# Attention layer: the scalar and vector engines' share of the next head pair's Q/K/V projections, rescheduled against the softmax steps

A Trainium2 kernel in raw Bass, reviewed for correctness before it was run.

## The reference

~~~python
import numpy as np
import jax
import jax.numpy as jnp
def _softmax(x, axis=-1):
    return jax.nn.softmax(x, axis=axis)
def _gelu(x):
    return jax.nn.gelu(x, approximate=True)
def _silu(x):
    return jax.nn.silu(x)
def _sigmoid(x):
    return jax.nn.sigmoid(x)
def _layernorm(x, axis=-1, eps=1e-05):
    m = jnp.mean(x, axis=axis, keepdims=True)
    v = jnp.var(x, axis=axis, keepdims=True)
    return (x - m) / jnp.sqrt(v + eps)
def _scatter_add(tgt, idx, src, axis=0):
    return tgt.at[idx].add(src)
def _segment_sum(src, seg, n):
    return jax.ops.segment_sum(src, seg, n)
kernel_name = 'mk_seq_preln_d2_jaxref_r4_36dde3'
def setup_inputs(seed: int=0):
    np.random.seed(seed)
    _w = jnp.asarray
    def _L0_attn_setup():
        import jax, jax.numpy as jnp
        import numpy as np
        from jax import lax
        D_MODEL = 256
        N_HEADS = 16
        D_HEAD = 64
        INNER = N_HEADS * D_HEAD
        EPS = 1e-12
        def _delta_net(x, Wq, Wk, Wv, Wbeta, b_beta, Wout):
            B, T, _ = x.shape
            H, D = (N_HEADS, D_HEAD)
            Q = (x @ Wq).reshape(B, T, H, D)
            K = (x @ Wk).reshape(B, T, H, D)
            V = (x @ Wv).reshape(B, T, H, D)
            beta = jax.nn.sigmoid(x @ Wbeta + b_beta)
            K = K / jnp.maximum(jnp.linalg.norm(K, axis=-1, keepdims=True), EPS)
            xs = (jnp.moveaxis(Q, 1, 0), jnp.moveaxis(K, 1, 0), jnp.moveaxis(V, 1, 0), jnp.moveaxis(beta, 1, 0))
            def step(W, inp):
                q_t, k_t, v_t, b_t = inp
                pred = jnp.einsum('bhij,bhj->bhi', W, k_t)
                err = v_t - pred
                W_new = W + b_t[..., None, None] * jnp.einsum('bhi,bhj->bhij', err, k_t)
                o_t = jnp.einsum('bhij,bhj->bhi', W_new, q_t)
                return (W_new, o_t)
            W0 = jnp.zeros((B, H, D, D), dtype=x.dtype)
            _, O = lax.scan(step, W0, xs)
            out = jnp.moveaxis(O, 0, 1).reshape(B, T, H * D)
            return out @ Wout
        key = jax.random.key(seed)
        ks = jax.random.split(key, 7)
        B, T = (4, 512)
        s = 1.0 / np.sqrt(D_MODEL)
        return {'x': jax.random.normal(ks[0], (B, T, D_MODEL), dtype=jnp.float32), 'Wq': jax.random.normal(ks[1], (D_MODEL, INNER), dtype=jnp.float32) * s, 'Wk': jax.random.normal(ks[2], (D_MODEL, INNER), dtype=jnp.float32) * s, 'Wv': jax.random.normal(ks[3], (D_MODEL, INNER), dtype=jnp.float32) * s, 'Wbeta': jax.random.normal(ks[4], (D_MODEL, N_HEADS), dtype=jnp.float32) * s, 'b_beta': jax.random.normal(ks[5], (N_HEADS,), dtype=jnp.float32) * 0.01, 'Wout': jax.random.normal(ks[6], (INNER, D_MODEL), dtype=jnp.float32) * (1.0 / np.sqrt(INNER))}
    _L0_attn_in = _L0_attn_setup()
    def _L0_ffn_setup():
        import jax, jax.numpy as jnp
        import numpy as np
        N_EXPERTS = 8
        CAP_FACTOR = 1.25
        BATCH, SEQ, DMODEL, DFF = (4, 512, 256, 1024)
        key = jax.random.key(seed)
        k0, k1, k2, k3 = jax.random.split(key, 4)
        x = jax.random.normal(k0, (BATCH, SEQ, DMODEL), dtype=jnp.float32)
        Wr = jax.random.normal(k1, (DMODEL, N_EXPERTS), dtype=jnp.float32) * 0.02
        W1 = jax.random.normal(k2, (N_EXPERTS, DMODEL, DFF), dtype=jnp.float32) * 0.02
        W2 = jax.random.normal(k3, (N_EXPERTS, DFF, DMODEL), dtype=jnp.float32) * 0.02
        return {'x': x, 'Wr': Wr, 'W1': W1, 'W2': W2}
    _L0_ffn_in = _L0_ffn_setup()
    def _L1_attn_setup():
        import jax, jax.numpy as jnp
        import numpy as np
        B, S, D = (2, 512, 256)
        H, P = (16, 64)
        NUM_OUT = 256
        key = jax.random.key(seed)
        ks = jax.random.split(key, 9)
        sc = 0.05
        return {'x': jax.random.normal(ks[0], (B, S, D), jnp.float32), 'q_w': jax.random.normal(ks[1], (H, P, D), jnp.float32) * sc, 'q_b': jax.random.normal(ks[2], (H, 1, P), jnp.float32) * sc, 'k_w': jax.random.normal(ks[3], (H, P, D), jnp.float32) * sc, 'k_b': jax.random.normal(ks[4], (H, 1, P), jnp.float32) * sc, 'v_w': jax.random.normal(ks[5], (H, P, D), jnp.float32) * sc, 'v_b': jax.random.normal(ks[6], (H, 1, P), jnp.float32) * sc, 'l_w': jax.random.normal(ks[7], (NUM_OUT, P * H), jnp.float32) * sc, 'l_b': jax.random.normal(ks[8], (1, NUM_OUT), jnp.float32) * sc}
    _L1_attn_in = _L1_attn_setup()
    def _L1_ffn_setup():
        import jax, jax.numpy as jnp
        import numpy as np
        NUM_EXPERTS = 8
        CAPACITY = 160
        key = jax.random.key(seed)
        ks = jax.random.split(key, 5)
        D, E, F = (256, NUM_EXPERTS, 1024)
        inputs = jax.random.normal(ks[0], (2, 512, D), dtype=jnp.float32)
        gate_w = jax.random.normal(ks[1], (D, E), dtype=jnp.float32) * 0.02
        gate_b = jnp.zeros((E,), dtype=jnp.float32)
        w1 = jax.random.normal(ks[2], (E, D, F), dtype=jnp.float32) * 0.02
        b1 = jnp.zeros((E, F), dtype=jnp.float32)
        w2 = jax.random.normal(ks[3], (E, F, D), dtype=jnp.float32) * 0.02
        b2 = jnp.zeros((E, D), dtype=jnp.float32)
        return {'inputs': inputs, 'gate_w': gate_w, 'gate_b': gate_b, 'w1': w1, 'b1': b1, 'w2': w2, 'b2': b2}
    _L1_ffn_in = _L1_ffn_setup()
    _d = {'L0_attn_x': _L0_attn_in['x'], 'L0_attn_Wq': _L0_attn_in['Wq'], 'L0_attn_Wk': _L0_attn_in['Wk'], 'L0_attn_Wv': _L0_attn_in['Wv'], 'L0_attn_Wbeta': _L0_attn_in['Wbeta'], 'L0_attn_b_beta': _L0_attn_in['b_beta'], 'L0_attn_Wout': _L0_attn_in['Wout'], 'L0_ffn_Wr': _L0_ffn_in['Wr'], 'L0_ffn_W1': _L0_ffn_in['W1'], 'L0_ffn_W2': _L0_ffn_in['W2'], 'L1_attn_q_w': _L1_attn_in['q_w'], 'L1_attn_q_b': _L1_attn_in['q_b'], 'L1_attn_k_w': _L1_attn_in['k_w'], 'L1_attn_k_b': _L1_attn_in['k_b'], 'L1_attn_v_w': _L1_attn_in['v_w'], 'L1_attn_v_b': _L1_attn_in['v_b'], 'L1_attn_l_w': _L1_attn_in['l_w'], 'L1_attn_l_b': _L1_attn_in['l_b'], 'L1_ffn_gate_w': _L1_ffn_in['gate_w'], 'L1_ffn_gate_b': _L1_ffn_in['gate_b'], 'L1_ffn_w1': _L1_ffn_in['w1'], 'L1_ffn_b1': _L1_ffn_in['b1'], 'L1_ffn_w2': _L1_ffn_in['w2'], 'L1_ffn_b2': _L1_ffn_in['b2']}
    _x0 = _d['L0_attn_x']
    _d['L0_attn_x'] = jax.random.normal(jax.random.fold_in(jax.random.key(seed), 1), (4, 1024, 256), dtype=_x0.dtype)
    del _x0
    return _d
def reference(L0_attn_x, L0_attn_Wq, L0_attn_Wk, L0_attn_Wv, L0_attn_Wbeta, L0_attn_b_beta, L0_attn_Wout, L0_ffn_Wr, L0_ffn_W1, L0_ffn_W2, L1_attn_q_w, L1_attn_q_b, L1_attn_k_w, L1_attn_k_b, L1_attn_v_w, L1_attn_v_b, L1_attn_l_w, L1_attn_l_b, L1_ffn_gate_w, L1_ffn_gate_b, L1_ffn_w1, L1_ffn_b1, L1_ffn_w2, L1_ffn_b2):
    def _L0_attn_ref(x, Wq, Wk, Wv, Wbeta, b_beta, Wout):
        import jax, jax.numpy as jnp
        import numpy as np
        from jax import lax
        D_MODEL = 256
        N_HEADS = 16
        D_HEAD = 64
        INNER = N_HEADS * D_HEAD
        EPS = 1e-12
        def _delta_net(x, Wq, Wk, Wv, Wbeta, b_beta, Wout):
            B, T, _ = x.shape
            H, D = (N_HEADS, D_HEAD)
            Q = (x @ Wq).reshape(B, T, H, D)
            K = (x @ Wk).reshape(B, T, H, D)
            V = (x @ Wv).reshape(B, T, H, D)
            beta = jax.nn.sigmoid(x @ Wbeta + b_beta)
            K = K / jnp.maximum(jnp.linalg.norm(K, axis=-1, keepdims=True), EPS)
            xs = (jnp.moveaxis(Q, 1, 0), jnp.moveaxis(K, 1, 0), jnp.moveaxis(V, 1, 0), jnp.moveaxis(beta, 1, 0))
            def step(W, inp):
                q_t, k_t, v_t, b_t = inp
                pred = jnp.einsum('bhij,bhj->bhi', W, k_t)
                err = v_t - pred
                W_new = W + b_t[..., None, None] * jnp.einsum('bhi,bhj->bhij', err, k_t)
                o_t = jnp.einsum('bhij,bhj->bhi', W_new, q_t)
                return (W_new, o_t)
            W0 = jnp.zeros((B, H, D, D), dtype=x.dtype)
            _, O = lax.scan(step, W0, xs)
            out = jnp.moveaxis(O, 0, 1).reshape(B, T, H * D)
            return out @ Wout
        return _delta_net(x, Wq, Wk, Wv, Wbeta, b_beta, Wout)
    def _L0_ffn_ref(x, Wr, W1, W2):
        import jax, jax.numpy as jnp
        import numpy as np
        N_EXPERTS = 8
        CAP_FACTOR = 1.25
        BATCH, SEQ, DMODEL, DFF = (4, 512, 256, 1024)
        B, S, D = x.shape
        E = W1.shape[0]
        cap = int(CAP_FACTOR * B * S / E)
        t = x.reshape(-1, D)
        probs = jax.nn.softmax(t @ Wr, axis=-1)
        idx = jnp.argmax(probs, axis=-1)
        pmax = jnp.max(probs, axis=-1)
        onehot = jax.nn.one_hot(idx, E, dtype=jnp.int32)
        pos = jnp.sum(jnp.cumsum(onehot, axis=0) * onehot, axis=-1) - 1
        kept = pos < cap
        flat = idx * cap + jnp.minimum(pos, cap - 1)
        disp = jnp.zeros((E * cap, D), t.dtype).at[flat].add(t * kept[:, None].astype(t.dtype))
        ein = disp.reshape(E, cap, D)
        h = jax.nn.relu(jnp.einsum('ecd,edf->ecf', ein, W1))
        eout = jnp.einsum('ecf,efd->ecd', h, W2).reshape(E * cap, D)
        comb = jnp.where(kept[:, None], eout[flat], t)
        factor = jnp.where(kept, pmax, jnp.ones_like(pmax))
        out = (comb * factor[:, None]).reshape(B, S, D)
        return out
    def _L1_attn_ref(x, q_w, q_b, k_w, k_b, v_w, v_b, l_w, l_b):
        import jax, jax.numpy as jnp
        import numpy as np
        B, S, D = (2, 512, 256)
        H, P = (16, 64)
        NUM_OUT = 256
        q = jnp.einsum('bsd,hpd->bhsp', x, q_w) + q_b
        k = jnp.einsum('bsd,hpd->bhsp', x, k_w) + k_b
        v = jnp.einsum('bsd,hpd->bhsp', x, v_w) + v_b
        scores = jnp.einsum('bhqp,bhkp->bhqk', q, k) / jnp.sqrt(jnp.float32(P))
        attn = jax.nn.softmax(scores, axis=2)
        ctx = jnp.einsum('bhqk,bhkp->bqhp', attn, v)
        concat = ctx.reshape(ctx.shape[0], ctx.shape[1], H * P)
        out = concat @ l_w.T + l_b
        return out
    def _L1_ffn_ref(inputs, gate_w, gate_b, w1, b1, w2, b2):
        import jax, jax.numpy as jnp
        import numpy as np
        NUM_EXPERTS = 8
        CAPACITY = 160
        D = inputs.shape[-1]
        tokens = inputs.reshape(-1, D)
        logits = tokens @ gate_w + gate_b
        probs = jax.nn.softmax(logits, axis=-1)
        expert_idx = jnp.argmax(probs, axis=-1)
        mask1 = jax.nn.one_hot(expert_idx, NUM_EXPERTS, dtype=jnp.float32)
        pos = jnp.sum(jnp.cumsum(mask1, axis=0) * mask1, axis=-1) - 1.0
        pos = pos.astype(jnp.int32)
        keep = (pos < CAPACITY).astype(jnp.float32)
        gate_prob = jnp.sum(probs * mask1, axis=-1)
        pos_oh = jax.nn.one_hot(pos, CAPACITY, dtype=jnp.float32)
        sec_mask = mask1[:, :, None] * pos_oh[:, None, :] * keep[:, None, None]
        combine_weights = sec_mask * gate_prob[:, None, None]
        dispatch = jnp.einsum('nec,nd->ecd', sec_mask, tokens)
        h = jax.nn.gelu(jnp.einsum('ecd,edf->ecf', dispatch, w1) + b1[:, None, :])
        expert_out = jnp.einsum('ecf,efd->ecd', h, w2) + b2[:, None, :]
        out = jnp.einsum('nec,ecd->nd', combine_weights, expert_out)
        return out.reshape(inputs.shape)
    x = L0_attn_x
    x = x + _L0_attn_ref(_layernorm(x, axis=-1), L0_attn_Wq, L0_attn_Wk, L0_attn_Wv, L0_attn_Wbeta, L0_attn_b_beta, L0_attn_Wout)
    x = x + _L0_ffn_ref(_layernorm(x, axis=-1), L0_ffn_Wr, L0_ffn_W1, L0_ffn_W2)
    x = x + _L1_attn_ref(_layernorm(x, axis=-1), L1_attn_q_w, L1_attn_q_b, L1_attn_k_w, L1_attn_k_b, L1_attn_v_w, L1_attn_v_b, L1_attn_l_w, L1_attn_l_b)
    x = x + _L1_ffn_ref(_layernorm(x, axis=-1), L1_ffn_gate_w, L1_ffn_gate_b, L1_ffn_w1, L1_ffn_b1, L1_ffn_w2, L1_ffn_b2)
    return x
_drawn_inputs = setup_inputs
def setup_inputs(seed=0):
    import zlib
    import numpy as np
    out = dict(_drawn_inputs(seed))
    spreads = {'L1_ffn_gate_b': (0.0, 0.8), 'L1_ffn_b1': (0.0, 0.8), 'L1_ffn_b2': (0.0, 2.0)}
    factors = {'L0_attn_b_beta': 8.0,
     'L0_ffn_Wr': 8.0,
     'L0_ffn_W1': 8.0,
     'L0_ffn_W2': 8.0,
     'L1_attn_q_w': 4.494,
     'L1_attn_q_b': 64.0,
     'L1_attn_k_w': 4.534,
     'L1_attn_k_b': 8.0,
     'L1_attn_v_w': 3.988,
     'L1_attn_v_b': 4.014,
     'L1_attn_l_w': 2.843,
     'L1_attn_l_b': 6.817,
     'L1_ffn_gate_w': 8.0,
     'L1_ffn_w1': 8.0,
     'L1_ffn_w2': 8.0}
    for name, (base, spread) in spreads.items():
        noise = np.random.default_rng([zlib.crc32(name.encode()), seed]).standard_normal(out[name].shape)
        drawn = base * np.exp(spread * noise) if base else spread * noise
        out[name] = jnp.asarray(drawn.astype(out[name].dtype))
    for name, factor in factors.items():
        out[name] = (out[name] * factor).astype(out[name].dtype)
    return out
~~~

## The kernel before

This version passed the check below.

Parts that the change does not touch are left out, as marked.

~~~python
import numpy as np
from contextlib import ExitStack
import concourse.bass as bass
from concourse import mybir
F32 = mybir.dt.float32
F32R = mybir.dt.float32r
BF16 = mybir.dt.bfloat16
I32 = mybir.dt.int32
U32 = mybir.dt.uint32
ALU = mybir.AluOpType
ACT = mybir.ActivationFunctionType
AX = mybir.AxisListType
P = 128
B, S, D = 4, 1024, 256
H, DH = 16, 64
HP = H // 2
KD = D // P
C = 64
NCH = S // C
SUB = 16
LEVELS = 2
LN_EPS = 1e-5
NORM_EPS = 1e-12
SQ_EPS = NORM_EPS * NORM_EPS
C_ID = 0
C_ID2 = C_ID + P
C_LVL = C_ID2 + C
C_CAUSAL = C_LVL + LEVELS * C
C_OWN = C_CAUSAL + C
C_SEL = C_OWN + C
C_BLK = C_SEL + SUB
C_SAME = C_BLK + C // SUB
C_TRI = C_SAME + P
C_ONE = C_TRI + P
C_EXP = C_ONE + P
C_RANK = C_EXP + 8
C_ALL = C_RANK + 8
# ... lines 38 to 60 left out
START = 2
# ... lines 62 to 72 left out
def delta_layer(nc, consts, x, Wq, Wk, Wv, Wbeta, b_beta, Wout, x1):
    held = []
    with ExitStack() as ctx:
        def sb(name, shape, dt=F32):
            return ctx.enter_context(nc.sbuf_tensor("dl_" + name, shape, dt))
        def sem(name):
            held.append(nc.alloc_semaphore(name="dl_" + name))
            return held[-1]
        bank = [ctx.enter_context(nc.psum_tensor(f"dl_bank{i}", [P, 512], F32)) for i in range(8)]
        BG, BP, BSP, BX, BTX, BXT = (0, 1), (2, 3), (4, 5), (0, 1), (2, 3), (4, 5)
        BXN, BBETA, BK, BV, BQ, BKT = 7, 7, (6, 7), (6, 7), (6, 7), (6, 7)
        BR, BU, BO, BN, BY = (6, 7), (6, 7), 6, 7, 6
# ... lines 85 to 108 left out
        K = sb("K", [P, B, HP, DH])
        V = sb("V", [P, B, HP, DH])
        QT = sb("QT", [P, HP, B, C])
        KT = sb("KT", [P, B, HP, C])
        PT = sb("PT", [P, B, HP, C])
        G = sb("G", [P, 2, HP, C])
# ... lines 115 to 119 left out
        TS = sb("TS", [P, 2 * HP, SUB])
        BT = sb("BT", [P, 2, LEVELS, HP, C])
        T = sb("T", [P, 2, HP, C])
        TT = sb("TT", [P, B, HP, C])
        X = sb("X", [P, 2, HP, C])
        N = sb("N", [P, B, HP, DH])
        R = sb("R", [P, B, HP, DH])
        U = sb("U", [P, B, HP, DH])
        OT = sb("OT", [P, HP, B, C])
# ... lines 129 to 146 left out
        N_WEIGHTS = 8
        ALL_WEIGHTS = 16 * N_WEIGHTS + START
        COLUMNS = 2 * (SUB - 1)
        CB = HP * SUB * SUB // 512
# ... lines 151 to 158 left out
        SLOTS = 8 + 2 * LEVELS
# ... lines 160 to 226 left out
        def _(act):
# ... lines 228 to 259 left out
            def pair_block(c, u, state=True, front=True):
                f = c * 2 + u
                keep_v(c, u, 0)
                keep_v(c, u, 1)
                before, after = ((c - 1, 1), (c, 1)) if u == 0 else ((c, 0), (c + 1, 0))
                def slot(s):
                    if state:
                        state_part(*before, s)
                    if front:
                        front_part(*after, s)
                slot(0)
                slot(1)
# ... lines 272 to 317 left out
        def _(dve):
# ... lines 319 to 453 left out
            def pair_block(c, u, state=True, front=True):
                before, after = ((c - 1, 1), (c, 1)) if u == 0 else ((c, 0), (c + 1, 0))
                def slot(s):
                    if state:
                        state_part(*before, s)
                    if front:
                        front_part(*after, s)
                inverse(c, u, slot)
            dve.memset(N[:], 0.0).then_inc(state0, 1)
# ... lines 463 to 471 left out
        def _(pe):
# ... lines 473 to 486 left out
            def turn_x(c, u):
                at = counts(c * 2 + (u + 1 + START), c * 4 + (2 * u - 2 + START))
                pe.wait_ge(weights, ALL_WEIGHTS)
                pe.wait_ge(xn_ok, at[0])
                if not first(c, u):
                    pe.wait_ge(n_ok, at[1])
                for k in range(KD):
# ... lines 494 to 505 left out
            def keys(c, u, j):
                pe.wait_ge(xc_ok, c * 2 + (u + 1 + START))
                if j == 1:
                    pe.wait_ge(z_ok, c * 2 + (u + 1 + START))
                elif not first(c, u):
                    pe.wait_ge(y_ok, c * 2 + (u - 1 + START))
                natural(grid(BK[j]), wk, u, j).then_inc(k_ps, 1)
# ... lines 513 to 659 left out
            def pair_block(c, u, state=True, front=True):
                before, after = ((c - 1, 1), (c, 1)) if u == 0 else ((c, 0), (c + 1, 0))
                def slot(s):
                    if state:
                        state_part(*before, s)
                    if front:
                        front_part(*after, s)
                inverse(c, u, slot)
            pe.wait_ge(weights, ALL_WEIGHTS)
# ... lines 669 to 671 left out
E_N = 8
F = 1024
NT = B * S // P
GT = 4
def expert_layer(nc, name, consts, x, Wr, br, W1, b1, W2, b2, cap, keeps_dropped, out, slots, answers):
# ... lines 677 to 680 left out
    FT = F // P
    biased = b1 is not None
    last_slot = E_N * cap - 1
    held = []
    with ExitStack() as ctx:
        def sb(n, shape, dt=F32):
            return ctx.enter_context(nc.sbuf_tensor(f"{name}_{n}", shape, dt))
        def sem(n):
            held.append(nc.alloc_semaphore(name=f"{name}_{n}"))
            return held[-1]
        bank = [ctx.enter_context(nc.psum_tensor(f"{name}_bank{i}", [P, 512], F32)) for i in range(8)]
# ... lines 692 to 733 left out
        N_CONST = 2 + (3 if biased else 0)
# ... lines 735 to 739 left out
        NB = len(blocks)
# ... lines 741 to 791 left out
        def _(act):
# ... lines 793 to 807 left out
            with act.Fori(0, E_N // 2) as i:
# ... lines 809 to 813 left out
                for u in range(2):
                    e = i * 2 + u
                    for n, (f, q) in enumerate(blocks):
                        if not biased and n % 2:
                            continue
                        act.wait_ge(h_ps, e * NB + n + 1)
# ... lines 820 to 826 left out
        def _(dve):
# ... lines 828 to 895 left out
            with dve.Fori(0, E_N // 2) as i:
                for u in range(2):
                    e = i * 2 + u
                    for j in range(nrow):
                        dve.wait_ge(rT_ps, e * nrow + j + 1)
                        dve.tensor_copy(rowsT[:, :, j * rp:(j + 1) * rp],
                                        bank[j % 2][:, 0:KD * rp].rearrange("p (k t) -> p k t", k=KD)).then_inc(rT_ok, 1)
                    if not biased:
                        for n_, (f, q) in enumerate(blocks):
                            if n_ % 2 == 0:
# ... lines 906 to 926 left out
        def _(pe):
# ... lines 928 to 950 left out
            with pe.Fori(0, E_N // 2) as i:
                for u in range(2):
# ... lines 953 to 961 left out
                    pe.wait_ge(w_in[u], i * 32 + 32)
                    for n, (f, q) in enumerate(blocks):
                        if biased:
                            pe.wait_ge(h_act, e * NB + max(n - 3, 0))
                        elif n % 2 == 0:
                            pe.wait_ge(h_act, e * (NB // 2) + max(n // 2 - 1, 0))
                        else:
                            pe.wait_ge(h_dve, e * (NB // 2) + max(n // 2 - 1, 0))
                        for k in range(KD):
                            last = pe.matmul(bank[2 + n % 4][:, 0:half], w1[:, u, k, f * P:(f + 1) * P],
                                             rowsT[:, k, q * half:(q + 1) * half],
                                             start=(k == 0), stop=(k == KD - 1))
                        last.then_inc(h_ps, 1)
                    for j in range(nrow):
                        at = counts(e * nrow + max(j - 1, 0), (e + 1) * on_act, (e + 1) * (NB - on_act))
                        pe.wait_ge(const_in, 16 * N_CONST)
                        pe.wait_ge(a_ok, at[0])
                        if j == 0:
                            pe.wait_ge(h_act, at[1])
                            pe.wait_ge(h_dve, at[2])
                        if biased:
                            pe.matmul(bank[6 + j % 2][0:rp, 0:D], cst[0:1, C_ONE:C_ONE + rp], b2_sb[:, e],
                                      start=True, stop=False)
                        for f in range(FT):
                            last = pe.matmul(bank[6 + j % 2][0:rp, 0:D], hid[:, f, j * rp:(j + 1) * rp],
                                             w2[:, u, f], start=(f == 0 and not biased), stop=(f == FT - 1))
                        last.then_inc(a_ps, 1)
    clear(nc, held)
TB = S // P
def attention_layer(nc, consts, x, WqT, WkT, WvT, bq, bk, bv, WoT, bo, out):
    QH = S // 512
    UNITS = 2 * TB
    held = []
    with ExitStack() as ctx:
        def sb(n, shape, dt=F32):
            return ctx.enter_context(nc.sbuf_tensor(f"at_{n}", shape, dt))
        def sem(n):
            held.append(nc.alloc_semaphore(name=f"at_{n}"))
            return held[-1]
        score = [ctx.enter_context(nc.psum_tensor(f"at_score{i}", [P, S], F32)) for i in range(2)]
        mix = ctx.enter_context(nc.psum_tensor("at_mix", [P, S], F32))
        bank = [ctx.enter_context(nc.psum_tensor(f"at_bank{i}", [P, 512], F32)) for i in range(2)]
        ident = sb("ident", [P, P])
        wqk = sb("wqk", [P, 2, 2, KD, P])
        wv = sb("wv", [P, KD, H * DH])
        wo = sb("wo", [P, HP, D])
        b_q, b_k = sb("b_q", [P, HP]), sb("b_k", [P, HP])
        b_v = sb("b_v", [P, H * DH])
        b_o = sb("b_o", [P, D])
        x_ln = sb("x_ln", [P, TB, D])
        x_res = sb("x_res", [P, TB, D])
        xn = sb("xn", [P, TB, D])
        bn = sb("bn", [P, TB, 6])
        mv = sb("mv", [P, TB, 2])
        eps = sb("eps", [P, 1])
        std = sb("std", [P, TB])
        rstd = sb("rstd", [P, TB])
        xT = sb("xT", [P, KD, S])
        Q = sb("Q", [P, 2, 2, S], F32R)
        KH = sb("KH", [P, 2, 2, S], F32R)
        KL = sb("KL", [P, 2, 2, S], F32R)
        V = sb("V", [P, 2, TB, P])
        E = sb("E", [P, 4, S])
        top, ntop, esum, rsum = (sb(n, [P, 4]) for n in ("top", "ntop", "esum", "rsum"))
        Vs = sb("Vs", [P, 4, DH])
        CT = sb("CT", [P, HP, S])
        const_in, eps_ok, x_in, r_in, res_ok, stored = map(sem, ("const_in", "eps_ok", "x_in", "r_in", "res_ok", "stored"))
        stats, moments, std_ok, rstd_ok, xn_ok, xT_ps, xT_ok = map(
            sem, ("stats", "moments", "std_ok", "rstd_ok", "xn_ok", "xT_ps", "xT_ok"))
        q_ps, qh_ok, ql_ok, k_ps, kh_ok, kl_ok, v_ps, v_ok = map(
            sem, ("q_ps", "qh_ok", "ql_ok", "k_ps", "kh_ok", "kl_ok", "v_ps", "v_ok"))
        s_ps, top_ok, ntop_ok, e_ok, rsum_ok, vs_ok, c_ps, ct_ok = map(
            sem, ("s_ps", "top_ok", "ntop_ok", "e_ok", "rsum_ok", "vs_ok", "c_ps", "ct_ok"))
        o_ps, y_ok = sem("o_ps"), sem("y_ok")
        late_in = sem("late_in")
        w_in = [sem(f"w_in{u}") for u in range(2)]
        start_counts(nc, held)
        ALL_CONST = 16 * 3 + START
        ALL_LATE = 16 * 4 + START
        x_t = x.rearrange("b (n p) d -> b p n d", p=P)
        out_t = out.rearrange("b (n p) d -> b p n d", p=P)
        HEAD = [slice(0, DH), slice(DH, P)]
        def over_pairs(eng, body):
            def batch(b, last):
                with eng.Fori(0, HP // 2 - 1) as a2:
                    for u in range(2):
                        body(b, a2 * 2 + u, u, b * (HP // 2) + a2, False, False)
                body(b, HP - 2, 0, b * (HP // 2) + HP // 2 - 1, False, False)
                body(b, HP - 1, 1, b * (HP // 2) + HP // 2 - 1, not last, last)
            with eng.Fori(0, B - 1) as b:
                batch(b, False)
            batch(B - 1, True)
        def piece_of(t, turn, end):
            if end:
                return []
            if turn:
                return {3: [("q", 0), ("q", 1)], 4: [("k", 0)], 5: [("k", 1)], 6: [("v", 0)], 7: [("v", 1)]}.get(t, [])
            return {1: [("q", 0)], 2: [("q", 1)], 3: [("k", 0)], 4: [("k", 1)], 5: [("v", 0)], 6: [("v", 1)]}.get(t, [])
        block = ctx.enter_context(nc.Block())
        @block.sync
        def _(sp):
            def weights_of(a, parity):
                for i, wt in enumerate((WqT, WkT)):
                    sp.dma_start(wqk[:, parity, i], wt.rearrange("(k p) n -> p k n", p=P)[:, :, bass.ts(a, P)]
                                 ).then_inc(w_in[parity], 16)
            sp.dma_start(x_ln[:], x_t[0]).then_inc(x_in, 16)
            sp.dma_start(ident[:], consts[:, C_ID:C_ID + P]).then_inc(const_in, 16)
            weights_of(0, 0)
            sp.dma_start(b_q[:], bq.rearrange("(a p) -> p a", p=P), allow_slow_non_contiguous=True).then_inc(const_in, 16)
            sp.dma_start(b_k[:], bk.rearrange("(a p) -> p a", p=P), allow_slow_non_contiguous=True).then_inc(const_in, 16)
            sp.dma_start(wv[:], WvT.rearrange("(k p) n -> p k n", p=P)).then_inc(late_in, 16)
            sp.dma_start(b_v[:], bv.unsqueeze(0).broadcast_to([P, H * DH])).then_inc(late_in, 16)
            weights_of(1, 1)
            sp.dma_start(x_res[:], x_t[0]).then_inc(r_in, 16)
            sp.dma_start(b_o[:], bo.unsqueeze(0).broadcast_to([P, D])).then_inc(late_in, 16)
            sp.dma_start(wo[:], WoT.rearrange("(a p) d -> p a d", p=P)).then_inc(late_in, 16)
            def next_weights(n, a, parity):
                sp.wait_ge(k_ps, n * 2 + 2 + START)
                weights_of(a, parity)
            def batch(b, last):
                with sp.Fori(0, HP // 2 - 1) as a2:
                    for u in range(2):
                        next_weights(b * HP + a2 * 2 + u, a2 * 2 + u + 2, u)
                if not last:
                    for u in range(2):
                        next_weights(b * HP + HP - 2 + u, u, u)
                    sp.wait_ge(xn_ok, b * TB + TB + START)
                    sp.dma_start(x_ln[:], x_t[b + 1]).then_inc(x_in, 16)
                sp.wait_ge(y_ok, b * TB + TB + START)
                sp.dma_start(out_t[b], x_res[:]).then_inc(stored, 16)
                sp.wait_ge(stored, b * 16 + 16 + START)
                if not last:
                    sp.dma_start(x_res[:], x_t[b + 1]).then_inc(r_in, 16)
            with sp.Fori(0, B - 1) as b:
                batch(b, False)
            batch(B - 1, True)
        @block.gpsimd
        def _(pool):
            pool.wait_ge(late_in, ALL_LATE)
            with pool.Fori(0, B) as b:
                pool.wait_ge(r_in, b * 16 + 16 + START)
                pool.tensor_tensor(x_res[:], x_res[:], b_o[:].unsqueeze(1).broadcast_to([P, TB, D]),
                                   ALU.add).then_inc(res_ok, 1)
        @block.scalar
        def _(act):
            counts = Counts(act, "at")
            def root(b):
                act.wait_ge(moments, b * TB + TB + START)
                act.activation(std[:], mv[:, :, 1], ACT.Sqrt, bias=eps[:, 0:1]).then_inc(std_ok, 1)
            def transposed(b, u):
                act.wait_ge(xT_ps, b * 4 + u + 1 + START)
                act.activation(xT[:, :, 2 * u * P:(2 * u + 2) * P].rearrange("p k (j t) -> p k j t", j=2),
                               bank[u % 2][:].rearrange("p (k j t) -> p k j t", k=KD, j=2),
                               ACT.Copy).then_inc(xT_ok, 1)
            def high(kind, n, a, parity, q):
                cols = slice(q * 512, (q + 1) * 512)
                at = counts(n * 2 + q + 1 + START)
                act.wait_ge(const_in, ALL_CONST)
                if kind == "q":
                    act.wait_ge(q_ps, at[0])
                    for h in range(2):
                        act.activation(Q[HEAD[h], parity, h, cols], bank[q][HEAD[h]], ACT.Identity,
                                       bias=b_q[HEAD[h], bass.ds(a, 1)]).then_inc(qh_ok, 1)
                if kind == "k":
                    act.wait_ge(k_ps, at[0])
                    for h in range(2):
                        for to in range(2):
                            act.activation(KH[HEAD[to], parity, h, cols], bank[q][HEAD[h]], ACT.Identity,
                                           bias=b_k[HEAD[h], bass.ds(a, 1)]).then_inc(kh_ok, 1)
            def exponentials(n, t, h):
                i = 2 * t + h
                act.wait_ge(ntop_ok, n * UNITS + i + 1 + START)
                act.wait_ge(c_ps, n * TB + t - 1 + START)
                act.activation(E[:, i % 4], score[h][:], ACT.Exp, scale=1.0 / 8.0,
                               bias=ntop[:, i % 4:i % 4 + 1], accum_out=esum[:, i % 4:i % 4 + 1]).then_inc(e_ok, 1)
            def body(b, a, parity, twos, turn, end):
                n = b * HP + a
                for t in range(TB):
                    after = (n, t + 1) if t + 1 < TB else (n + 1, 0)
                    last = end and t == TB - 1
                    if not last:
                        exponentials(*after, 0)
                    if turn and t == 0:
                        root(b + 1)
                    for kind, q in piece_of(t, turn, end):
                        high(kind, n + 1, 0 if turn else a + 1, 1 - parity, q)
                    if not last:
                        exponentials(*after, 1)
                    if turn and t in (1, 2):
                        transposed(b + 1, 2 * t - 2)
                        transposed(b + 1, 2 * t - 1)
                at = counts(n * TB + TB + START)
                act.wait_ge(const_in, ALL_CONST)
                act.wait_ge(c_ps, at[0])
                act.activation(CT[:, bass.ds(a, 1)].rearrange("p o s -> p (o s)"), mix[:], ACT.Copy).then_inc(ct_ok, 1)
            act.wait_ge(eps_ok, 1 + START)
            root(0)
            for u in range(TB // 2):
                transposed(0, u)
            for q in range(QH):
                high("q", 0, 0, 0, q)
            for q in range(QH):
                high("k", 0, 0, 0, q)
            exponentials(0, 0, 0)
            exponentials(0, 0, 1)
            over_pairs(act, body)
        @block.vector
        def _(dve):
            counts = Counts(dve, "at")
            def statistics(b):
                dve.wait_ge(x_in, b * 16 + 16 + START)
                for j in range(TB):
                    dve.bn_stats(bn[:, j], x_ln[:, j]).then_inc(stats, 1)
                for j in range(TB):
                    at = counts(b * TB + j + 1 + START)
                    dve.wait_ge(const_in, ALL_CONST)
                    dve.wait_ge(stats, at[0])
                    dve.bn_aggr(mv[:, j], bn[:, j]).then_inc(moments, 1)
            def normalise(b):
                dve.wait_ge(std_ok, b + 1 + START)
                dve.reciprocal(rstd[:], std[:]).then_inc(rstd_ok, 1)
                dve.wait_ge(rstd_ok, b + 1 + START)
                for j in range(TB):
                    dve.tensor_scalar(xn[:, j], x_ln[:, j], mv[:, j, 0:1], rstd[:, j:j + 1],
                                      ALU.subtract, ALU.mult).then_inc(xn_ok, 1)
            def low(kind, n, a, parity, q):
                cols = slice(q * 512, (q + 1) * 512)
                if kind == "q":
                    at = counts(n * 4 + 2 * q + 2 + START)
                    dve.wait_ge(const_in, ALL_CONST)
                    dve.wait_ge(qh_ok, at[0])
                    for h in range(2):
                        dve.scalar_tensor_tensor(Q[HEAD[1 - h], parity, h, cols], bank[q][HEAD[h]],
                                                 b_q[HEAD[h], bass.ds(a, 1)], Q[HEAD[h], parity, h, cols].bitcast(F32),
                                                 ALU.add, ALU.subtract).then_inc(ql_ok, 1)
                if kind == "k":
                    at = counts(n * 8 + 4 * q + 4 + START)
                    dve.wait_ge(const_in, ALL_CONST)
                    dve.wait_ge(kh_ok, at[0])
                    for h in range(2):
                        dve.scalar_tensor_tensor(KL[HEAD[h], parity, h, cols], bank[q][HEAD[h]],
                                                 b_k[HEAD[h], bass.ds(a, 1)], KH[HEAD[h], parity, h, cols].bitcast(F32),
                                                 ALU.add, ALU.subtract).then_inc(kl_ok, 1)
                    for h in range(2):
                        dve.wait_ge(kl_ok, n * 8 + 4 * q + h + 1 + START)
                        dve.tensor_copy(KL[HEAD[1 - h], parity, h, cols],
                                        KL[HEAD[h], parity, h, cols].bitcast(F32)).then_inc(kl_ok, 1)
                if kind == "v":
                    dve.wait_ge(v_ps, n * 2 + q + 1 + START)
                    dve.tensor_tensor(V[:, parity, 4 * q:4 * q + 4], bank[q][:].rearrange("p (j d) -> p j d", j=4),
                                      b_v[:, bass.ts(a, P)].unsqueeze(1).broadcast_to([P, 4, P]),
                                      ALU.add).then_inc(v_ok, 1)
            def maximum(n, t, h):
                i = 2 * t + h
                dve.wait_ge(s_ps, n * UNITS + i + 1 + START)
                dve.tensor_reduce(top[:, i % 4:i % 4 + 1], score[h][:], AX.X, ALU.max).then_inc(top_ok, 1)
                dve.wait_ge(top_ok, n * UNITS + i + 1 + START)
                dve.tensor_scalar(ntop[:, i % 4:i % 4 + 1], top[:, i % 4:i % 4 + 1], -1.0 / 8.0, None,
                                  ALU.mult).then_inc(ntop_ok, 1)
            def scale_values(n, t, parity):
                i = 2 * t % 4
                dve.wait_ge(e_ok, n * UNITS + 2 * t + 2 + START)
                dve.reciprocal(rsum[:, i:i + 2], esum[:, i:i + 2]).then_inc(rsum_ok, 1)
                dve.wait_ge(rsum_ok, n * TB + t + 1 + START)
                dve.wait_ge(v_ok, n * 2 + t // 4 + 1 + START)
                dve.wait_ge(c_ps, n * TB + t - 1 + START)
                for h in range(2):
                    dve.tensor_scalar(Vs[:, i + h], V[:, parity, t, HEAD[h]], rsum[:, i + h:i + h + 1],
                                      None, ALU.mult).then_inc(vs_ok, 1)
            def add_residual(b):
                dve.wait_ge(res_ok, b + 1 + START)
                for j in range(TB):
                    dve.wait_ge(o_ps, b * TB + j + 1 + START)
                    dve.tensor_tensor(x_res[:, j], bank[j % 2][:, 0:D], x_res[:, j], ALU.add).then_inc(y_ok, 1)
            def body(b, a, parity, twos, turn, end):
                n = b * HP + a
                for t in range(TB):
                    after = (n, t + 1) if t + 1 < TB else (n + 1, 0)
                    scale_values(n, t, parity)
                    if not (end and t == TB - 1):
                        maximum(*after, 0)
                        maximum(*after, 1)
                    if turn and t == 0:
                        statistics(b + 1)
                    if turn and t == 1:
                        normalise(b + 1)
                    for kind, q in piece_of(t, turn, end):
                        low(kind, n + 1, 0 if turn else a + 1, 1 - parity, q)
                if turn or end:
                    add_residual(b)
            dve.memset(eps[:], LN_EPS).then_inc(eps_ok, 1)
            dve.wait_ge(const_in, ALL_CONST)
            statistics(0)
            normalise(0)
            for q in range(QH):
                low("q", 0, 0, 0, q)
            for q in range(QH):
                low("k", 0, 0, 0, q)
            maximum(0, 0, 0)
            maximum(0, 0, 1)
            dve.wait_ge(late_in, ALL_LATE)
            for q in range(QH):
                low("v", 0, 0, 0, q)
            over_pairs(dve, body)
        @block.tensor
        def _(pe):
            counts = Counts(pe, "at")
            def turn_x(b, u):
                if u < 2:
                    pe.wait_ge(v_ok, b * HP * 2 + u - 1 + START)
                else:
                    pe.wait_ge(xT_ok, b * 4 + u - 1 + START)
                pe.wait_ge(xn_ok, b * TB + 2 * u + 2 + START)
                for k in range(KD):
                    for j in range(2):
                        last = pe.transpose(bank[u % 2][:, (k * 2 + j) * P:(k * 2 + j + 1) * P],
                                            xn[:, 2 * u + j, k * P:(k + 1) * P], ident[:])
                last.then_inc(xT_ps, 1)
            def project(kind, b, outputs, n, a, parity, twos, q):
                if kind == "q":
                    at = counts(n * 2 + q - 1 + START, b * 4 + 4 + START, outputs * TB + START)
                    pe.wait_ge(const_in, ALL_CONST)
                    pe.wait_ge(w_in[parity], twos * 32 + 32 + START)
                    pe.wait_ge(v_ok, at[0])
                    pe.wait_ge(xT_ok, at[1])
                    pe.wait_ge(y_ok, at[2])
                if kind == "k":
                    at = counts(n * 4 + 2 * q + 2 + START)
                    pe.wait_ge(const_in, ALL_CONST)
                    pe.wait_ge(ql_ok, at[0])
                if kind == "v":
                    at = counts(n * 8 + 4 * q + 2 + START)
                    pe.wait_ge(const_in, ALL_CONST)
                    pe.wait_ge(kl_ok, at[0])
                    for j in range(4):
                        for k in range(KD):
                            last = pe.matmul(bank[q][:, j * P:(j + 1) * P], xT[:, k, (4 * q + j) * P:(4 * q + j + 1) * P],
                                             wv[:, k, bass.ts(a, P)], start=(k == 0), stop=(k == KD - 1))
                    last.then_inc(v_ps, 1)
                else:
                    for k in range(KD):
                        last = pe.matmul(bank[q][:], wqk[:, parity, 0 if kind == "q" else 1, k],
                                         xT[:, k, q * 512:(q + 1) * 512], start=(k == 0), stop=(k == KD - 1))
                    last.then_inc(q_ps if kind == "q" else k_ps, 1)
            def scores(n, t, h, parity):
                i = 2 * t + h
                pe.wait_ge(e_ok, n * UNITS + i - 1 + START)
                if i == 0:
                    pe.wait_ge(ql_ok, n * 4 + 4 + START)
                    pe.wait_ge(kl_ok, n * 8 + 8 + START)
                for part in (KH, KL):
                    for q in range(QH):
                        last = pe.matmul(score[h][:, q * 512:(q + 1) * 512], part[:, parity, h, t * P:(t + 1) * P],
                                         Q[:, parity, h, q * 512:(q + 1) * 512], start=part is KH, stop=part is KL)
                last.then_inc(s_ps, 1)
            def context(n, t):
                pe.wait_ge(vs_ok, n * UNITS + 2 * t + 2 + START)
                if t == 0:
                    pe.wait_ge(ct_ok, n + START)
                for q in range(QH):
                    for h in range(2):
                        i = (2 * t + h) % 4
                        last = pe.matmul(mix[HEAD[h], q * 512:(q + 1) * 512], Vs[:, i],
                                         E[:, i, q * 512:(q + 1) * 512], start=(t == 0), stop=(t == TB - 1))
                last.then_inc(c_ps, 1)
            def output(b, end):
                pe.wait_ge(ct_ok, b * HP + HP + START)
                for j in range(TB):
                    if j == 0:
                        pe.wait_ge(v_ok, 2 * B * HP + START if end else (b + 1) * HP * 2 + 2 + START)
                    if j >= 2:
                        pe.wait_ge(y_ok, b * TB + j - 1 + START)
                    for a in range(HP):
                        last = pe.matmul(bank[j % 2][:, 0:D], CT[:, a, j * P:(j + 1) * P], wo[:, a],
                                         start=(a == 0), stop=(a == HP - 1))
                    last.then_inc(o_ps, 1)
            def body(b, a, parity, twos, turn, end):
                n = b * HP + a
                for t in range(TB):
                    after = (n, t + 1) if t + 1 < TB else (n + 1, 0)
                    its = parity if t + 1 < TB else 1 - parity
                    last = end and t == TB - 1
                    if not last:
                        scores(*after, 0, its)
                    for kind, q in piece_of(t, turn, end):
                        project(kind, b + 1 if turn else b, b, n + 1, 0 if turn else a + 1, 1 - parity, twos + parity, q)
                    if not last:
                        scores(*after, 1, its)
                    context(n, t)
                    if turn and t in (1, 2):
                        turn_x(b + 1, 2 * t - 2)
                        turn_x(b + 1, 2 * t - 1)
                if turn or end:
                    output(b, end)
            pe.wait_ge(const_in, ALL_CONST)
            for u in range(TB // 2):
                turn_x(0, u)
            for kind in ("q", "k"):
                for q in range(QH):
                    project(kind, 0, 0, 0, 0, 0, 0, q)
            scores(0, 0, 0, 0)
            scores(0, 0, 1, 0)
            pe.wait_ge(late_in, ALL_LATE)
            for q in range(QH):
                project("v", 0, 0, 0, 0, 0, 0, q)
            over_pairs(pe, body)
    clear(nc, held)
def seq_kernel(nc, consts, x, Wq, Wk, Wv, Wbeta, b_beta, Wout, Wr, W1, W2,
               WqT, bq, WkT, bk, WvT, bv, WoT, bo, gate_w, gate_b, w1, b1, w2, b2, out):
    def scratch(name, shape):
        return nc.dram_tensor(name, shape, F32, kind="Internal").ap()
    x1, x2, x3 = (scratch(n, [B, S, D]) for n in ("x1", "x2", "x3"))
    cap0, cap1 = int(1.25 * B * S / E_N), 160
    slots0, answers0 = scratch("slots0", [E_N * cap0, D]), scratch("answers0", [E_N * cap0, D])
    slots1, answers1 = scratch("slots1", [E_N * cap1, D]), scratch("answers1", [E_N * cap1, D])
    delta_layer(nc, consts, x, Wq, Wk, Wv, Wbeta, b_beta, Wout, x1)
    expert_layer(nc, "m0", consts, x1, Wr, None, W1, None, W2, None, cap0, True, x2, slots0, answers0)
    attention_layer(nc, consts, x2, WqT, WkT, WvT, bq, bk, bv, WoT, bo, x3)
    expert_layer(nc, "m1", consts, x3, gate_w, gate_b, w1, b1, w2, b2, cap1, False, out, slots1, answers1)
def kernel(**inputs):
    import concourse.bacc as bacc
    from concourse.bass_utils import run_bass_kernel_spmd
    def rows(name):
        a = np.asarray(inputs[name])
        return np.ascontiguousarray(a.reshape(-1, a.shape[-1]).T)
    flat = lambda name: np.ascontiguousarray(np.asarray(inputs[name]).reshape(-1))
    plain = lambda name: np.ascontiguousarray(inputs[name])
    arrays = {"consts": shape_constants()}
    for n in ("x", "Wq", "Wk", "Wv", "Wbeta", "b_beta", "Wout"):
        arrays["L0_attn_" + n] = plain("L0_attn_" + n)
    for n in ("Wr", "W1", "W2"):
        arrays["L0_ffn_" + n] = plain("L0_ffn_" + n)
    for n in ("q", "k", "v", "l"):
        arrays[f"L1_attn_{n}_w"] = rows(f"L1_attn_{n}_w")
        arrays[f"L1_attn_{n}_b"] = flat(f"L1_attn_{n}_b")
    for n in ("gate_w", "gate_b", "w1", "b1", "w2", "b2"):
        arrays["L1_ffn_" + n] = plain("L1_ffn_" + n)
    nc = bacc.Bacc("TRN2", target_bir_lowering=False, num_devices=1)
    args = [nc.dram_tensor(n, a.shape, mybir.dt.from_np(a.dtype), kind="ExternalInput").ap() for n, a in arrays.items()]
    out = nc.dram_tensor("out", (B, S, D), F32, kind="ExternalOutput").ap()
    seq_kernel(nc, *args, out)
    r = run_bass_kernel_spmd(nc, [arrays], core_ids=[0])
    return r.results[0]["out"]
~~~

## The change

While one head pair's key blocks go through scores, softmax and context, the attention layer also projects Q, K and V for the next pair, in pieces spread over the steps. The change has ScalarE and VectorE finish each piece one step after TensorE projects it. ScalarE can then run both exponentials of a step back to back, and neither engine stalls the softmax on a projection that has just been issued. VectorE drains the piece of the last step after the loop.

~~~diff
--- before.py
+++ after.py
@@ -1138,16 +1138,15 @@
                 n = b * HP + a
                 for t in range(TB):
                     after = (n, t + 1) if t + 1 < TB else (n + 1, 0)
                     last = end and t == TB - 1
+                    for kind, q in piece_of(t - 1, turn, end):
+                        high(kind, n + 1, 0 if turn else a + 1, 1 - parity, q)
                     if not last:
                         exponentials(*after, 0)
+                        exponentials(*after, 1)
                     if turn and t == 0:
                         root(b + 1)
-                    for kind, q in piece_of(t, turn, end):
-                        high(kind, n + 1, 0 if turn else a + 1, 1 - parity, q)
-                    if not last:
-                        exponentials(*after, 1)
                     if turn and t in (1, 2):
                         transposed(b + 1, 2 * t - 2)
                         transposed(b + 1, 2 * t - 1)
                 at = counts(n * TB + TB + START)
@@ -1244,10 +1243,12 @@
                     if turn and t == 0:
                         statistics(b + 1)
                     if turn and t == 1:
                         normalise(b + 1)
-                    for kind, q in piece_of(t, turn, end):
+                    for kind, q in piece_of(t - 1, turn, end):
                         low(kind, n + 1, 0 if turn else a + 1, 1 - parity, q)
+                for kind, q in piece_of(TB - 1, turn, end):
+                    low(kind, n + 1, 0 if turn else a + 1, 1 - parity, q)
                 if turn or end:
                     add_residual(b)
             dve.memset(eps[:], LN_EPS).then_inc(eps_ok, 1)
             dve.wait_ge(const_in, ALL_CONST)
~~~

## The check

The check is the build for the chip, then a run in the instruction-level simulator with its race detector on. The run must end, and the outputs must be finite and agree with the reference within bounds. The ways it can end:

A. it passes
B. a data race: two accesses to the same memory (SBUF, PSUM or DRAM) that nothing orders, a PSUM bank conflict among them
C. a semaphore race: a wait that different increments can meet, or an increment or clear that is not ordered with a wait and can change what the wait sees
D. deadlock or hang: instructions wait on each other for ever, whether the build finds the cycle, the simulator stops, or the run times out
E. NaN or inf turns up in an output or on the way
F. wrong values: finite, but they differ from the reference by more than the check allows
G. a read of memory that was never written or still holds another tile's data, or an access out of bounds
H. the build refuses the kernel: no space, an operand or instruction that the hardware rules do not allow, or a check of the builder such as low-precision accumulation
I. the chip stops the program with an error

## The review, before the run

TensorE's program is unchanged. At step `t` it runs `scores(*after, 0, its)`, then `project` for `piece_of(t)`, then `scores(*after, 1, its)`, then `context(n, t)`. ScalarE and VectorE now handle `piece_of(t - 1)`. All three queues run in order, so the main risk is a wait whose increment has moved behind something TensorE has not yet issued.

**Ordinary pairs (`turn` false).** Pieces are q0 at 1, q1 at 2, k0 at 3, k1 at 4, v0 at 5, v1 at 6.
- `project("k")` waits for `ql_ok`. k0 at step 3 needs `low` of q0, now on VectorE at step 2. k1 at step 4 needs q1, now at step 3.
- `project("v")` waits for `kl_ok`. v0 at step 5 needs k0, now at step 4; v1 at step 6 needs k1, now at step 5.
- Producer and consumer of one bank stay two steps apart, so a one-step delay fits.
- `scores` with `i == 0` runs at step 7 and needs `kl_ok` of k1, done at step 5.
- `scale_values` of the next pair needs `v_ok`, complete by step 7.

**Turn pair (`a = HP - 1` in batches 0 to 2).** Pieces are `3: [("q", 0), ("q", 1)], 4: [("k", 0)]`, and so on. q0 and k0 share `bank[0]` and are only one step apart. This place deserves the least trust.

Take batch 0, n = 7, t = 4, START = 2:
- TensorE issues `scores(7, 5, 0)`, which brings `s_ps` to 7·16 + 11 + 2 = 125. It then enters `project("k", …, q=0)` for pair 8.
- That call waits for `ql_ok` at `n * 4 + 2 * q + 2 + START` = 36. Eight finished pairs have left `ql_ok` at 8·4 + 2 = 34. The missing two come only from `low("q", 8, …, 0)`.
- VectorE at t = 3 had `piece_of(2)`, which is empty on a turn. Its `low` of q0 is at t = 4, after `maximum(*after, 0)` and `maximum(*after, 1)`.
- `maximum(7, 5, 1)` waits for `s_ps` at 7·16 + 11 + 1 + 2 = 126. That increment belongs to `scores(7, 5, 1)`, which TensorE issues after the blocked projection.
- ScalarE does not break the cycle. It does `high` of q0 and q1, then `exponentials(7, 5, 0)`, then waits on `ntop_ok` for (5, 1).

TensorE waits for VectorE and VectorE waits for TensorE. In the earlier text, `low` of q0 and q1 ran on VectorE at t = 3, whose maxima need only the scores TensorE issues at t = 3, so `ql_ok` was met by t = 4. The turn pair runs in the first batch, because `over_pairs` passes `not last` as `turn`.

**Checked for an earlier failure in pairs 0 to 6 and before this step:**
- Projection banks: TensorE's write is guarded by `v_ok`, `ql_ok` or `kl_ok`; VectorE's read follows all ScalarE reads through `qh_ok` and `kh_ok`. No wait was removed.
- `E[:, i % 4]`: the rewrite at t + 1 waits `c_ps` for context t − 1. Safe.
- `score[h]`: TensorE waits `e_ok` for index i − 2. Safe.
- `top`, `ntop`, `esum`: reuse four indices later is ordered through `s_ps`, `e_ok`, `ntop_ok` and `c_ps`.
- `Q`, `KH`, `KL` and `V` alternate by `parity`, and the delay does not reach the next use of the same half.
- `piece_of(-1)` gives an empty list. ScalarE never sees v1 on a turn, but `high` does nothing for "v" except a satisfied wait. VectorE's extra loop after step 7 covers v1.
- `root`, `statistics`, `normalise`, `turn_x` and `transposed` complete at steps 0 to 2 of the turn without a cycle.
- Increment totals per pair are the same as before. Each semaphore still has one compute engine raising it.
- Shapes, dtypes, rounding splits and accumulation flags are untouched, so values would not change if the run could end.

Chances: A 2%, B 1%, C 1%, D 94%, E 0.5%, F 0.5%, G 0.5%, H 0.3%, I 0.2%.

Forecast: D

## The result

The version deadlocked.

~~~text
DeadlockException: Deadlock detected!
simulate(): machine quiescent with 16 timeline(s) still parked — deadlock:
  core 0 I-10042: parked on DeviceAcquire { device: Engine { engine: PE, component: WAIT_STAGE }, role: OTHER, parts: DeviceParts { mask: 65535, mode: 0 } }
  core 0 I-10042: parked on SemWait { wait: SyncWait { sync_type: semaphore, id: 115, ant_name: Some("at_ql_ok"), wait_mode: sem_ge_reg, wait_value: None, wait_reg: Some("PE_at_count0") }, receive_overhead_ns: 29 }
  core 0 I-10043: parked on DeviceAcquire { device: Engine { engine: PE, component: WAIT_STAGE }, role: OTHER, parts: DeviceParts { mask: 65535, mode: 0 } }
  core 0 I-10045: parked on DeviceAcquire { device: Engine { engine: PE, component: WAIT_STAGE }, role: OTHER, parts: DeviceParts { mask: 65535, mode: 0 } }
  core 0 I-12256: parked on SemWait { wait: SyncWait { sync_type: semaphore, id: 130, ant_name: Some("at_y_ok"), wait_mode: sem_ge_reg, wait_value: None, wait_reg: Some("SP_tmp_5676") }, receive_overhead_ns: 0 }
  core 0 I-12357: parked on DeviceAcquire { device: Engine { engine: DVE, component: WAIT_STAGE }, role: OTHER, parts: DeviceParts { mask: 65535, mode: 0 } }
  core 0 I-5755: parked on SemWait { wait: SyncWait { sync_type: semaphore, id: 103, ant_name: Some("at_r_in"), wait_mode: sem_ge_reg, wait_value: None, wait_reg: Some("Pool_tmp_5752") }, receive_overhead_ns: 35 }
  core 0 I-5756: parked on DeviceAcquire { device: Engine { engine: Pool, component: WAIT_STAGE }, role: OTHER, parts: DeviceParts { mask: 65535, mode: 0 } }
  core 0 I-6409: parked on SemWait { wait: SyncWait { sync_type: semaphore, id: 123, ant_name: Some("at_ntop_ok"), wait_mode: sem_ge_reg, wait_value: None, wait_reg: Some("Activation_tmp_6406") }, receive_overhead_ns: 4 }
  core 0 I-8023: parked on SemWait { wait: SyncWait { sync_type: semaphore, id: 121, ant_name: Some("at_s_ps"), wait_mode: sem_ge_reg, wait_value: None, wait_reg: Some("DVE_tmp_8020") }, receive_overhead_ns: 7 }
  core 0 I-8025: parked on DeviceAcquire { device: Engine { engine: DVE, component: WAIT_STAGE }, role: OTHER, parts: DeviceParts { mask: 65535, mode: 0 } }
  Core 0: DVE waits for PE, PE waits for DVE.
  The program has branches, so an instruction said to be still to come may never run.
  Core 0: DVE is stuck at I-8023 (TensorReduce, kernel.py:1216): at_s_ps (Sem121) is 125 and must be >= 126. PE I-9098 (Matmult, kernel.py:1315) adds 1 on each pass of its loop, and PE is stuck in that loop at I-10042; 125 more instructions would add to it.
[cut]
~~~

## The repair

A later version passed the same check. Against the failing version:

~~~diff
--- before.py
+++ after.py
@@ -1049,19 +1049,19 @@
                 body(b, HP - 2, 0, b * (HP // 2) + HP // 2 - 1, False, False)
                 body(b, HP - 1, 1, b * (HP // 2) + HP // 2 - 1, not last, last)
             with eng.Fori(0, B - 1) as b:
                 batch(b, False)
             batch(B - 1, True)
         def piece_of(t, turn, end):
             if end:
                 return []
             if turn:
-                return {3: [("q", 0), ("q", 1)], 4: [("k", 0)], 5: [("k", 1)], 6: [("v", 0)], 7: [("v", 1)]}.get(t, [])
+                return {3: [("q", 0), ("q", 1)], 5: [("k", 0), ("k", 1)], 7: [("v", 0), ("v", 1)]}.get(t, [])
             return {1: [("q", 0)], 2: [("q", 1)], 3: [("k", 0)], 4: [("k", 1)], 5: [("v", 0)], 6: [("v", 1)]}.get(t, [])
         block = ctx.enter_context(nc.Block())
         @block.sync
         def _(sp):
             def weights_of(a, parity):
                 for i, wt in enumerate((WqT, WkT)):
                     sp.dma_start(wqk[:, parity, i], wt.rearrange("(k p) n -> p k n", p=P)[:, :, bass.ts(a, P)]
                                  ).then_inc(w_in[parity], 16)
             sp.dma_start(x_ln[:], x_t[0]).then_inc(x_in, 16)
~~~

## Why

**The lines.** The change makes VectorE run `low` for `piece_of(t - 1, turn, end)` instead of `piece_of(t, turn, end)`. TensorE still projects `piece_of(t)` at step `t`. In the turn table, `3: [("q", 0), ("q", 1)], 4: [("k", 0)]`, the projection of k0 comes only one step after that of q0. `project("k")` waits on `ql_ok`, which above its starting count only `low("q", ...)` raises.

**Which trip.** The tool has VectorE in a TensorReduce with `at_s_ps` at 125 and 126 required. `maximum` waits for `n * UNITS + i + 1 + START`. With UNITS = 16 and START = 2, 126 gives 16n + i = 123, so n = 7 and i = 11: step 5, head 1. That call is made at step 4 of pair 7, the turn pair of batch 0.

**Code order at step 4.**
- TensorE: `scores(7, 5, 0)`, then `project` of k0 for pair 8, then `scores(7, 5, 1)`.
- VectorE: `scale_values(7, 4)`, `maximum(7, 5, 0)`, `maximum(7, 5, 1)`, then `low` of q0 and q1 for pair 8.

**Events.**
1. `scores(7, 5, 0)` brings `s_ps` to 7·16 + 11 + 2 = 125, which releases `maximum(7, 5, 0)`.
2. TensorE reaches `project("k")` with n = 8, q = 0 and waits for `ql_ok` at 8·4 + 0 + 2 + 2 = 36. Pairs 0 to 7, with START, give 8·4 + 2 = 34. The other two come from `low` of q0.
3. VectorE waits in `maximum(7, 5, 1)`, one call before that `low`, for the increment of `scores(7, 5, 1)`. TensorE holds that call behind its blocked projection.

So VectorE waits for TensorE and TensorE waits for VectorE. TensorE's parked wait on `at_ql_ok` uses register `PE_at_count0`. This fits `project("k")`, which takes its value from `counts(...)`; `scores` waits on `ql_ok` without it.

The other semaphore waits that the report prints follow from the cycle. ScalarE needs `ntop_ok` from the blocked `maximum`. SP needs `y_ok` from the end of the batch, and the Pool engine needs the next `x_res` load.

**Why ordinary pairs pass.** Their table puts q0 at 1 and k0 at 3, k0 at 3 and v0 at 5. There are two steps between producer and consumer, so a delay of one fits. Before the change, `low` of q0 and q1 ran at step 3 of the turn, ahead of k0 at step 4.

**The repair.** It changes only the turn row of `piece_of`, which all three engines read. The new row is `{3: [("q", 0), ("q", 1)], 5: [("k", 0), ("k", 1)], 7: [("v", 0), ("v", 1)]}`.
- k0 moves from 4 to 5. VectorE's `low` of q0 and q1 at step 4 now stands behind maxima whose scores TensorE can issue without meeting a k projection.
- v0 moves from 6 to 7, and it has to. With k0 at 5, `low` of k0 falls at step 6, and v0 at step 6 would meet the same cycle through `kl_ok`.
- k1 stays at 5 and v1 stays at 7; they only share dictionary entries now.

This is a cure. The wait that could not be met becomes one that is met in program order, and no wait was removed. The later version ran through the same check. The one-step delay and the back-to-back exponentials stay, so ScalarE's new order was not at fault.

**Not settled.** The report is cut, and the value of `at_ql_ok` is not printed; 34 is a count from the code. Moving only k0 was not run.

## On a chip

The chip would hang too. The two waits can never be met, the skill's PSUM page gives VectorE a strict FIFO queue and has matmuls start and complete in program order, and "Debugging Trainium Hangs" lists unsatisfiable semaphore waits among the causes of hangs. No chip run is shown.

## The review in hindsight

The review was right in both the letter and the mechanism. The deciding step was to test the two rows of `piece_of` separately. It noted that ordinary pairs keep "two steps apart", then singled out the turn row, where q0 and k0 are "only one step apart".

It then wrote out each engine's order at n = 7, t = 4 and computed both waits. Its prediction that `s_ps` would stand at 125 with 126 needed is exactly what the tool printed. It also explained that ScalarE does not break the cycle, which agrees with the parked wait on `at_ntop_ok`.

Its "Checked" list does not conflict with the run. The machine got through pairs 0 to 6 and stopped at the predicted step. No real flaw shows.

## What to carry to other kernels

When one engine's share of a pipelined step is delayed, find for each piece the smallest distance between its projection and the first instruction that waits on its drained result. Check every variant of the schedule, the boundary variant included, because one row may have slack that another lacks. Where the distance is no larger than the delay, write both queues in order for that step and see whether each wait's increment lies behind the other. When one piece is moved later to make room, check the pieces that depend on it: here k0 moving to step 5 required v0 at step 7.
